# A change to a kernel

A Trainium2 kernel in Tile for eight cores. Each change is traced through the code before it is run; then its result is given, and at the end why.

## The inputs

From the reference program:

~~~python
kernel_name = 'mk_adaln_d1_jaxref_r8_b2a806'
~~~

The reference program's inputs, by name, type and shape, before any split over the cores:

~~~text
L0_attn_hidden_states: bfloat16 [2, 512, 512]
L0_attn_Wq: bfloat16 [512, 4096]
L0_attn_bq: bfloat16 [4096]
L0_attn_Wk: bfloat16 [512, 1024]
L0_attn_bk: bfloat16 [1024]
L0_attn_Wv: bfloat16 [512, 1024]
L0_attn_bv: bfloat16 [1024]
L0_attn_Wo: bfloat16 [4096, 512]
L0_attn_bo: bfloat16 [512]
L0_ffn_gate_w: bfloat16 [8, 512]
L0_ffn_base_w: bfloat16 [512, 512]
L0_ffn_base_b: bfloat16 [512]
L0_ffn_lora_A: bfloat16 [8, 16, 512]
L0_ffn_lora_B: bfloat16 [8, 512, 16]
L0_c: bfloat16 [2, 512]
L0_wmod: bfloat16 [512, 3072]
~~~

## The kernel

This version passes the check below.

~~~python
import contextlib
import numpy as np
import ml_dtypes
import concourse.bass as bass
import concourse.tile as tile
from concourse import mybir
from concourse.libnrt import (
    PhysicalAddress,
    get_dma_mask_from_physical,
    logical_to_physical_core_id,
)
BF = mybir.dt.bfloat16
F32 = mybir.dt.float32
ACTF = mybir.ActivationFunctionType
ALU = mybir.AluOpType
AX = mybir.AxisListType
ENG = mybir.EngineType
EPS = 1e-5
NH = 8
QS = 128.0 ** -0.5
BIG = 3.0e38
def input_shard_spec():
    hd = ("core_b", "hbm")
    return {
        "L0_attn_hidden_states": ("core_a", None, None),
        "L0_c": ("core_a", None),
        "L0_attn_Wq": (None, hd),
        "L0_attn_bq": (hd,),
        "L0_attn_Wk": (None, hd),
        "L0_attn_bk": (hd,),
        "L0_attn_Wv": (None, hd),
        "L0_attn_bv": (hd,),
        "L0_attn_Wo": (hd, None),
    }
def _tables():
    half = 64
    inv = 1.0 / 10000.0 ** (np.arange(half, dtype=np.float32) / half)
    ang = np.arange(512, dtype=np.float32)[None, :] * inv[:, None].astype(np.float32)
    c, s = np.cos(ang), np.sin(ang)
    bf = ml_dtypes.bfloat16
    ident = np.eye(128, dtype=np.float32)
    mask = np.where(np.arange(128)[None, :] <= np.arange(128)[:, None], 0.0, 1e30)
    cs = np.concatenate([np.concatenate([c, c]), np.concatenate([s, -s])], axis=1)
    mk = np.concatenate([np.zeros((128, 384)), mask], axis=1)
    return ident.astype(bf), cs.astype(bf), mk.astype(bf)
def kernel(tc, ins, outs):
    nc = tc.nc
    x, out = ins["L0_attn_hidden_states"], outs[0]
    ident_np, cs_np, mask_np = _tables()
    ident_d = nc.inline_tensor(ident_np, name="ident_d")
    cs_d = nc.inline_tensor(cs_np, name="cs_d")
    mask_d = nc.inline_tensor(mask_np, name="mask_d")
    with contextlib.ExitStack() as st:
        cst = st.enter_context(tc.sbuf_pool(name="cst", bufs=1))
        wk = st.enter_context(tc.sbuf_pool(name="wk", bufs=3))
        pw = st.enter_context(tc.sbuf_pool(name="pw", bufs=4))
        sm = st.enter_context(tc.sbuf_pool(name="sm", bufs=4))
        pss = st.enter_context(tc.psum_pool(name="pss", bufs=3))
        pst = st.enter_context(tc.psum_pool(name="pst", bufs=2))
        psa = st.enter_context(tc.psum_pool(name="psa", bufs=1))
        cpb = psa.tile([128, 512], F32, name="cpb")
        acc = [psa.tile([128, 2, 256], F32, name=f"acc{n}") for n in range(2)]
        def tp_half():
            return pst.tile([128, 512], BF, name="tp")
        pid = nc.sync.partition_id()
        xt = cst.tile([128, 4, 512], BF, name="xt")
        xi = x[0].rearrange("(i p) d -> p i d", p=128)
        c_rows = cst.tile([4, 128], BF, name="c_rows")
        ident = cst.tile([128, 128], BF, name="ident")
        wm1 = cst.tile([128, 4, 1024], BF, name="wm1")
        cs = cst.tile([128, 1024], BF, name="cs")
        maskt = cst.tile([128, 512], BF, name="maskt")
        wkt = cst.tile([128, 4, 256], BF, name="wkt")
        wqt = cst.tile([128, 4, 1024], BF, name="wqt")
        wvt = cst.tile([128, 4, 256], BF, name="wvt")
        b_rows = cst.tile([20, 128], BF, name="b_rows")
        wmod_v = ins["L0_wmod"].rearrange("(k p) n -> p k n", p=128)
        wq_v = ins["L0_attn_Wq"].rearrange("(k p) n -> p k n", p=128)
        nc.sync.dma_start(out=xt[:, 0, :], in_=xi[:, 0])
        nc.scalar.dma_start(out=c_rows[:], in_=ins["L0_c"][0].rearrange("(k p) -> k p", p=128))
        nc.scalar.dma_start(out=ident[:], in_=ident_d[:, :])
        nc.sync.dma_start(out=xt[:, 1, :], in_=xi[:, 1])
        nc.sync.dma_start(out=xt[:, 2:4, :], in_=xi[:, 2:4])
        nc.scalar.dma_start(out=wm1[:, :, 0:512], in_=wmod_v[:, :, 0:512])
        nc.sync.dma_start(out=wm1[:, :, 512:1024], in_=wmod_v[:, :, 512:1024])
        nc.sync.dma_start(out=wkt[:], in_=ins["L0_attn_Wk"].rearrange("(k p) n -> p k n", p=128))
        nc.sync.dma_start(out=wqt[:, :, 0:256], in_=wq_v[:, :, 0:256])
        nc.sync.dma_start(out=cs[:], in_=cs_d[:, :])
        nc.sync.dma_start(out=wvt[:], in_=ins["L0_attn_Wv"].rearrange("(k p) n -> p k n", p=128))
        for name, lo, n in (("L0_attn_bq", 0, 8), ("L0_attn_bk", 8, 2), ("L0_attn_bv", 10, 2),
                            ("L0_attn_bo", 12, 4), ("L0_ffn_base_b", 16, 4)):
            nc.gpsimd.dma_start(out=b_rows[lo:lo + n, :], in_=ins[name].rearrange("(k p) -> k p", p=128))
        nc.gpsimd.dma_start(out=maskt[:], in_=mask_d[:, :])
        nc.sync.dma_start(out=wqt[:, :, 256:1024], in_=wq_v[:, :, 256:1024])
        wot = cst.tile([128, 8, 512], BF, name="wot")
        nc.sync.dma_start(out=wot[:], in_=ins["L0_attn_Wo"].rearrange("(h p) n -> p h n", p=128))
        wm2 = cst.tile([128, 4, 2048], BF, name="wm2")
        nc.sync.dma_start(out=wm2[:], in_=wmod_v[:, :, 1024:3072])
        bw = cst.tile([128, 4, 512], BF, name="bw")
        nc.sync.dma_start(out=bw[:], in_=ins["L0_ffn_base_w"].rearrange("(o p) d -> p o d", p=128))
        la = cst.tile([128, 512], BF, name="la")
        nc.sync.dma_start(out=la[:], in_=ins["L0_ffn_lora_A"].rearrange("e r d -> (e r) d"))
        gw = cst.tile([8, 512], BF, name="gw")
        nc.sync.dma_start(out=gw[:], in_=ins["L0_ffn_gate_w"][:, :])
        lb = cst.tile([128, 4, 8, 16], BF, name="lb")
        for o in range(4):
            nc.sync.dma_start(out=lb[:, o], in_=ins["L0_ffn_lora_B"].rearrange("e (o p) r -> p o e r", p=128)[:, o])
        xo = cst.tile([128, 512], BF, name="xo")
        for g in range(2):
            nc.sync.dma_start(out=xo[g * 64:(g + 1) * 64, :],
                              in_=x[0, bass.ds((pid % 4) * 64 + (256 if g == 0 else 0), 64), :])
        C, S = cs[:, 0:512], cs[:, 512:1024]
        epst = cst.tile([128, 1], F32, name="epst")
        nc.vector.memset(epst[:], EPS)
        oneb = cst.tile([128, 128], BF, name="oneb")
        nc.vector.memset(oneb[:], 1.0 / 512.0)
        nc.scalar.preload_act_table_set("natural_log_exp_and_others")
        tx = [cst.tile([128, 4, 4, 64], BF, name=f"tx{g}") for g in range(2)]
        rx = [cst.tile([128, 4, 4, 64], BF, name=f"rx{g}") for g in range(2)]
        ysend = [cst.tile([64, 512], BF, name=f"ysend{g}") for g in range(2)]
        yall = [cst.tile([64, 8, 512], BF, name=f"yall{g}") for g in range(2)]
        ms = tc.manual_schedule()
        ms.__enter__()
        mv = cst.tile([128, 4, 2], F32, name="mv")
        rs = cst.tile([128, 4], F32, name="rs")
        silT = cst.tile([128, 4], BF, name="silT")
        xn = cst.tile([128, 4, 512], BF, name="xn")
        hT = cst.tile([128, 4, 512], BF, name="hT")
        def stats(i):
            stt = sm.tile([128, 6], F32, name="stt")
            nc.vector.bn_stats(stt[:], xt[:, i, :])
            nc.vector.bn_aggr(mv[:, i, :], stt[:])
        def rstd(i):
            nc.scalar.activation(rs[:, i:i + 2], mv[:, i:i + 2, 1], ACTF.Ln, bias=epst[:])
            nc.scalar.activation(rs[:, i:i + 2], rs[:, i:i + 2], ACTF.Exp, scale=-0.5)
        def norm(i):
            nc.vector.tensor_scalar(xn[:, i, :], xt[:, i, :], mv[:, i, 0:1], rs[:, i:i + 1],
                                    ALU.subtract, ALU.mult)
        def warm(n):
            for _ in range(n):
                nc.tensor.matmul(cpb[:, 0:128], lhsT=oneb[:], rhs=oneb[:], start=True, stop=True)
        hps = [pss.tile([128, 2, 512], BF, name="ps") for _ in range(2)]
        def xtrans(i):
            for k in range(4):
                nc.tensor.transpose(hps[k // 2][:, k % 2, i * 128:(i + 1) * 128],
                                    xn[:, i, k * 128:(k + 1) * 128], ident[:])
        warm(30)
        cT = tp_half()
        nc.tensor.transpose(cT[:, 0:4], c_rows[:], ident[0:4, 0:4])
        warm(16)
        e_c = sm.tile([128, 4], F32, name="e_c")
        nmr = cst.tile([128, 1], F32, name="nmr")
        nc.scalar.activation(e_c[:], cT[:, 0:4], ACTF.Exp, scale=-1.0)
        stats(0)
        stats(1)
        rstd(0)
        stats(2)
        stats(3)
        rstd(2)
        nc.vector.tensor_scalar_add(e_c[:], e_c[:], 1.0)
        nc.vector.reciprocal(e_c[:], e_c[:])
        nc.vector.tensor_tensor(silT[:], cT[:, 0:4], e_c[:], ALU.mult)
        norm(0)
        nc.vector.scalar_tensor_tensor(nmr[:], mv[:, 2, 0:1], -1.0, rs[:, 2:3], ALU.mult, ALU.mult)
        nc.scalar.activation(xn[:, 2, :], xt[:, 2, :], ACTF.Identity, bias=nmr[:], scale=rs[:, 2:3])
        norm(1)
        norm(3)
        warm(12)
        xtrans(0)
        xtrans(1)
        mod_ps = pss.tile([128, 8], F32, name="ps")
        for j in range(8):
            for k in range(4):
                nc.tensor.matmul(mod_ps[:, j:j + 1], lhsT=wm1[:, k, j * 128:(j + 1) * 128],
                                 rhs=silT[:, k:k + 1], start=(k == 0), stop=(k == 3))
        xtrans(3)
        xtrans(2)
        sa = cst.tile([128, 4], F32, name="sa")
        ca1 = cst.tile([128, 4], F32, name="ca1")
        nc.vector.tensor_copy(sa[:], mod_ps[:, 0:4])
        nc.vector.tensor_scalar_add(ca1[:], mod_ps[:, 4:8], 1.0)
        for k in range(4):
            tp = hps[k // 2][:, k % 2, :]
            if k < 2:
                nc.vector.tensor_scalar(hT[:, k, :], tp, ca1[:, k:k + 1], sa[:, k:k + 1], ALU.mult, ALU.add)
            else:
                nc.scalar.activation(hT[:, k, :], tp, ACTF.Identity, bias=sa[:, k:k + 1], scale=ca1[:, k:k + 1])
        bp = tp_half()
        nc.tensor.transpose(bp[:, 0:20], b_rows[:], ident[0:20, 0:20])
        bT = cst.tile([128, 20], F32, name="bT")
        nc.vector.tensor_copy(bT[:], bp[:, 0:20])
        bqs = cst.tile([128, 8], F32, name="bqs")
        nc.vector.tensor_scalar_mul(bqs[:], bT[:, 0:8], -QS)
        ms.__exit__(None, None, None)
        region = []
        def manual(*engines):
            if region:
                region.pop().__exit__(None, None, None)
            if engines:
                region.append(tc.manual_schedule(engines=set(engines)))
                region[0].__enter__()
        manual(ENG.PE, ENG.Pool)
        kr = cst.tile([128, 2, 512], BF, name="kr")
        qr = cst.tile([128, NH, 512], BF, name="qr")
        vt = cst.tile([128, 4, 2, 129], BF, name="vt")
        nc.gpsimd.memset(vt[:, :, :, 128:129], 1.0)
        def rope(dst, ps, bias, scale, fast):
            qb = wk.tile([128, 512], BF, name="qb")
            t1 = wk.tile([128, 512], BF, name="t1")
            t2 = wk.tile([128, 512], BF, name="t2")
            e = nc.vector if fast else nc.gpsimd
            def first():
                nc.scalar.activation(qb[:], ps, ACTF.Identity, bias=bias, scale=scale)
                e.tensor_tensor(t1[:], qb[:], C, ALU.mult)
            def second():
                nc.vector.tensor_tensor(t2[0:64, :], qb[64:128, :], S[64:128, :], ALU.mult)
                nc.vector.tensor_tensor(t2[64:128, :], qb[0:64, :], S[0:64, :], ALU.mult)
                e.tensor_tensor(dst, t1[:], t2[:], ALU.add)
            return [first, second]
        def proj(wt, col):
            ps = pss.tile([128, 512], F32, name="ps")
            for k in (0, 2, 1, 3):
                nc.tensor.matmul(ps[:], lhsT=wt[:, k, col:col + 128], rhs=hT[:, k, :],
                                 start=(k == 0), stop=(k == 3))
            return ps
        def proj_k(g, fast=False):
            ps = proj(wkt, g * 128)
            return rope(kr[:, g, :], ps[:], bT[:, 8 + g:9 + g], 1.0, fast)
        def proj_q(h, fast=False):
            ps = proj(wqt, h * 128)
            return rope(qr[:, h, :], ps[:], bqs[:, h:h + 1], -QS, fast)
        def proj_v(i2):
            ps = pss.tile([128, 512], F32, name="ps")
            for i in (2 * i2, 2 * i2 + 1):
                for k in range(4):
                    nc.tensor.matmul(ps[:, (i % 2) * 256:(i % 2 + 1) * 256],
                                     lhsT=hT[:, k, i * 128:(i + 1) * 128], rhs=wvt[:, k, :],
                                     start=(k == 0), stop=(k == 3))
            nc.scalar.copy(vt[:, 2 * i2:2 * i2 + 2, :, 0:128], ps[:].rearrange("p (i g n) -> p i g n", i=2, g=2))
        mdx = cst.tile([128, 16], F32, name="mdx")
        gb2 = cst.tile([128, 4], F32, name="gb2")
        gabo = cst.tile([128, 4], F32, name="gabo")
        gbb = cst.tile([128, 4], F32, name="gbb")
        bwT = cst.tile([128, 4, 512], BF, name="bwT")
        laT = cst.tile([128, 4, 128], BF, name="laT")
        gwT = cst.tile([128, 4, 8], BF, name="gwT")
        lbT = cst.tile([128, 512], BF, name="lbT")
        xr = cst.tile([128, 4, 128], F32, name="xr")
        xc = cst.tile([128, 4, 128], F32, name="xc")
        mp = cpb[:, 272:288]
        def mod2_mm(part):
            for j in range(part * 4, part * 4 + 4):
                for k in range(4):
                    nc.tensor.matmul(mp[:, j:j + 1], lhsT=wm2[:, k, j * 128:(j + 1) * 128],
                                     rhs=silT[:, k:k + 1], start=(k == 0), stop=(k == 3))
        def mod2():
            sg = sm.tile([128, 16], F32, name="sg")
            ab = sm.tile([128, 16], F32, name="ab")
            nc.vector.tensor_scalar(sg[:], mp, 0.0, 0.5, ALU.is_ge, ALU.subtract)
            nc.vector.tensor_scalar_mul(ab[:], mp, -1.0)
            nc.vector.tensor_tensor(ab[:], ab[:], mp, ALU.max)
            nc.vector.tensor_scalar(ab[:], ab[:], 0.25, 2.0, ALU.max, ALU.mult)
            nc.vector.tensor_tensor(mdx[:], ab[:], sg[:], ALU.mult)
            nc.vector.tensor_copy(mdx[:, 4:8], mp[:, 4:8])
            nc.vector.tensor_scalar_add(mdx[:, 8:12], mp[:, 8:12], 1.0)
            nc.vector.tensor_scalar_mul(gb2[:], mdx[:, 12:16], 2.0)
            nc.vector.tensor_tensor(gabo[:], mdx[:, 0:4], bT[:, 12:16], ALU.mult)
            nc.vector.tensor_tensor(gbb[:], mdx[:, 12:16], bT[:, 16:20], ALU.mult)
        def gb_fold(o):
            nc.vector.tensor_scalar_mul(bw[:, o, :], bw[:, o, :], mdx[:, 12 + o:13 + o])
            lbo = lb[:, o].rearrange("p e r -> p (e r)")
            nc.vector.tensor_scalar_mul(lbo, lbo, gb2[:, o:o + 1])
        later = []
        def const_tp():
            return pss.tile([128, 512], BF, name="ps")
        def const_bw(k):
            tp = const_tp()
            for o in range(4):
                nc.tensor.transpose(tp[:, o * 128:(o + 1) * 128], bw[:, o, k * 128:(k + 1) * 128], ident[:])
            later.append(lambda: nc.vector.tensor_copy(bwT[:, k, :], tp[:]))
        def const_lora():
            tp = pss.tile([128, 544], BF, name="ps")
            for k in range(4):
                nc.tensor.transpose(tp[:, k * 128:(k + 1) * 128], la[:, k * 128:(k + 1) * 128], ident[:])
                nc.tensor.transpose(tp[:, 512 + k * 8:520 + k * 8], gw[:, k * 128:(k + 1) * 128], ident[0:8, 0:8])
            def rest():
                nc.vector.tensor_copy(laT[:].rearrange("p k e -> p (k e)"), tp[:, 0:512])
                nc.vector.tensor_copy(gwT[:].rearrange("p k e -> p (k e)"), tp[:, 512:544])
            later.append(rest)
        def const_lb():
            tp = const_tp()
            for o in range(4):
                nc.tensor.transpose(tp[:, o * 128:(o + 1) * 128], lb[:, o].rearrange("p e r -> p (e r)"), ident[:])
            later.append(lambda: nc.vector.tensor_copy(lbT[:], tp[:]))
        def const_x():
            tp = const_tp()
            for k in range(4):
                nc.tensor.transpose(tp[:, k * 128:(k + 1) * 128], xo[:, k * 128:(k + 1) * 128], ident[:])
            def bc(col):
                return col[:].rearrange("p (k o) -> p k o", o=1).broadcast_to([128, 4, 128])
            def rest():
                nc.vector.tensor_tensor(xr[:], tp[:].rearrange("p (k t) -> p k t", k=4), bc(gabo), ALU.add)
                nc.gpsimd.tensor_tensor(xc[:], xr[:], bc(gbb), ALU.add)
            later.append(rest)
        class Unit:
            def __init__(self, h, tiles, grp):
                self.h, self.tiles, self.grp = h, tiles, grp
            def scores(self):
                h, g = self.h, self.h // 4
                n = len(self.tiles)
                self.off = [0] * n
                for a in range(1, n):
                    self.off[a] = self.off[a - 1] + (self.tiles[a - 1] + 1) * 128
                self.tot = self.off[-1] + (self.tiles[-1] + 1) * 128
                self.nm = sm.tile([128, 2], F32, name="nm")
                self.pr = pw.tile([128, 512], BF, name="pr")
                self.sp = pss.tile([128, 512], F32, name="ps")
                for a, i in enumerate(self.tiles):
                    L = (i + 1) * 128
                    nc.tensor.matmul(self.sp[:, self.off[a]:self.off[a] + L],
                                     lhsT=qr[:, h, i * 128:(i + 1) * 128], rhs=kr[:, g, 0:L],
                                     start=True, stop=True)
            def softmax(self):
                for a, i in enumerate(self.tiles):
                    L = (i + 1) * 128
                    s = self.sp[:, self.off[a]:self.off[a] + L]
                    nc.vector.tensor_tensor_reduce(s, s, maskt[:, 512 - L:512], 1.0, BIG, ALU.add, ALU.min,
                                                   self.nm[:, a:a + 1])
                for a, i in enumerate(self.tiles):
                    L = (i + 1) * 128
                    o = self.off[a]
                    nc.scalar.activation(self.pr[:, o:o + L], self.sp[:, o:o + L], ACTF.Exp, scale=-1.0,
                                         bias=self.nm[:, a:a + 1])
            def transp_mm(self):
                self.tp = pst.tile([128, 512], BF, name="tp")
                self.pt = pw.tile([128, 512], BF, name="pt")
                for j in range(self.tot // 128):
                    nc.tensor.transpose(self.tp[:, j * 128:(j + 1) * 128], self.pr[:, j * 128:(j + 1) * 128], ident[:])
            def transp_evac(self):
                nc.vector.tensor_copy(self.pt[:, 0:self.tot], self.tp[:, 0:self.tot])
            def pv(self):
                h, g = self.h, self.h // 4
                for a, i in enumerate(self.tiles):
                    cp = cpb[:, (i % 2) * 129:(i % 2 + 1) * 129]
                    for j in range(i + 1):
                        p0 = self.off[a] + j * 128
                        nc.tensor.matmul(cp, lhsT=self.pt[:, p0:p0 + 128], rhs=vt[:, j, g, :],
                                         start=(j == 0), stop=(j == i))
        ctx, cn = {}, {}
        def ctx_evac(u):
            c = wk.tile([128, 256], BF, name="cn")
            rl = sm.tile([128, 2], F32, name="rl")
            nc.vector.reciprocal(rl[:], cpb[:, 0:258].rearrange("p (i n) -> p i n", i=2)[:, :, 128])
            for i in range(2):
                nc.scalar.mul(c[:, i * 128:(i + 1) * 128], cpb[:, i * 129:i * 129 + 128], rl[:, i:i + 1])
            cn[u.h] = c
        def ctx_transp(u):
            g = u.h // 4
            tp = pst.tile([128, 512], BF, name="tp")
            for o in (0, 128):
                nc.tensor.transpose(tp[:, o:o + 128], cn[u.h][:, o:o + 128], ident[:])
            c = wk.tile([128, 256], BF, name="ctx")
            if u.grp:
                nc.vector.tensor_scalar_add(c[:], tp[:, 0:256], bT[:, 10 + g:11 + g])
            else:
                nc.scalar.activation(c[:], tp[:, 0:256], ACTF.Identity, bias=bT[:, 10 + g:11 + g])
            ctx[u.h] = c
        def wo(h):
            for n in range(4):
                nc.tensor.matmul(acc[n // 2][:, n % 2, :], lhsT=wot[:, h, n * 128:(n + 1) * 128], rhs=ctx[h][:],
                                 start=(h == 0 and n % 2 == 0), stop=(h == NH - 1 and n % 2 == 1))
        def acc_evac(g):
            for n in range(4):
                src = acc[n // 2][:, n % 2, :].rearrange("p (j t) -> p j t", j=4)
                if n < 2:
                    nc.scalar.activation(tx[g][:, :, n, :], src, ACTF.Copy, scale=mdx[:, n:n + 1])
                else:
                    nc.vector.tensor_scalar_mul(tx[g][:, :, n, :], src, mdx[:, n:n + 1])
        with tc.collective(replica_groups=[list(range(8))], sems=4,
                           shared_outs=[r[:] for r in rx] + [y[:] for y in yall]) as cc:
            def arms():
                for arm in tc.SwitchCoreId([ENG.Pool]):
                    chip = arm.logical - arm.logical % 8
                    yield arm, arm.logical % 8, [
                        logical_to_physical_core_id(chip + r, arm.node_id_4) for r in range(8)]
            def dst_of(arm, phys, ap, sem):
                pa = PhysicalAddress.from_phys(phys, node_id=arm.node_id_4)
                return bass.Dst(ap, rid=pa.rid, pnc=pa.pnc, write_sem=sem.sem)
            def exchange(g):
                for arm, me, phys in arms():
                    b, s = me // 4, me % 4
                    cc.remote_dma_fused([
                        bass.RemoteDMATransfer(
                            dma_engine_mask=0xF << (4 * (s ^ j)), src=tx[g][:, j],
                            dst=dst_of(arm, phys[4 * b + j], rx[g][:, s], cc.sems[g]))
                        for j in range(4)])
                cc.wait_inc(cc.sems[g], 16, acquire=[rx[g][:]])
            def send_y(g):
                for arm, me, phys in arms():
                    if me:
                        cc.remote_dma_fused([bass.RemoteDMATransfer(
                            dma_engine_mask=get_dma_mask_from_physical(phys[me], phys[0]), src=ysend[g][:],
                            dst=dst_of(arm, phys[0], yall[g][:, me], cc.sems[2 + g]))])
            def wait_y(g):
                for arm, me, phys in arms():
                    if not me:
                        cc.wait_inc(cc.sems[2 + g], sum(
                            get_dma_mask_from_physical(phys[r], phys[0]).bit_count() for r in range(1, 8)),
                            acquire=[yall[g][:]])
            def chain(g):
                tok = slice(g * 64, (g + 1) * 64)
                xp = pst.tile([128, 4, 64], F32, name="tp")
                for s in range(4):
                    nc.tensor.matmul(xp[:].rearrange("p k t -> p (k t)"), lhsT=ident[:],
                                     rhs=rx[g][:, s].rearrange("p k t -> p (k t)"), start=(s == 0), stop=(s == 3))
                x1 = sm.tile([128, 4, 64], BF, name="x1")
                nc.vector.tensor_tensor(x1[:], xp[:], xr[:, :, tok], ALU.add)
                sq = sm.tile([128, 4, 64], BF, name="sq")
                nc.vector.tensor_tensor(sq[:], x1[:], x1[:], ALU.mult)
                x1c = sm.tile([128, 4, 64], BF, name="x1c")
                yield
                stp = pst.tile([128, 2, 64], F32, name="tp")
                for k in range(4):
                    nc.tensor.matmul(stp[:, 0, :], lhsT=oneb[:], rhs=x1[:, k, :], start=(k == 0), stop=(k == 3))
                for k in range(4):
                    nc.tensor.matmul(stp[:, 1, :], lhsT=oneb[:], rhs=sq[:, k, :], start=(k == 0), stop=(k == 3))
                var = sm.tile([128, 64], F32, name="var")
                nc.scalar.activation(var[:], stp[:, 0, :], ACTF.Square)
                nc.vector.tensor_tensor(x1c[:], xp[:], xc[:, :, tok], ALU.add)
                nc.vector.tensor_tensor(var[:], stp[:, 1, :], var[:], ALU.subtract)
                nc.scalar.activation(var[:], var[:], ACTF.Ln, bias=epst[:])
                nc.scalar.activation(var[:], var[:], ACTF.Exp, scale=-0.5)
                u = sm.tile([128, 4, 64], F32, name="u")
                nc.vector.tensor_tensor(u[:], x1[:], stp[:, 0:1, :].broadcast_to([128, 4, 64]), ALU.subtract)
                nc.vector.tensor_tensor(u[:], u[:], var[:].rearrange("p (o t) -> p o t", o=1)
                                        .broadcast_to([128, 4, 64]), ALU.mult)
                h2 = sm.tile([128, 4, 64], BF, name="h2")
                for k in range(4):
                    if k % 2 == 0:
                        nc.vector.tensor_scalar(h2[:, k, :], u[:, k, :], mdx[:, 8 + k:9 + k], mdx[:, 4 + k:5 + k],
                                                ALU.mult, ALU.add)
                    else:
                        nc.scalar.activation(h2[:, k, :], u[:, k, :], ACTF.Identity, bias=mdx[:, 4 + k:5 + k],
                                             scale=mdx[:, 8 + k:9 + k])
                yield
                gp = pss.tile([128, 128], F32, name="ps")
                lgp, lowp = gp[0:64, 0:8], gp[:, 64:128]
                for k in range(4):
                    nc.tensor.matmul(lgp, lhsT=h2[:, k, :], rhs=gwT[:, k, :], start=(k == 0), stop=(k == 3))
                for k in range(4):
                    nc.tensor.matmul(lowp, lhsT=laT[:, k, :], rhs=h2[:, k, :], start=(k == 0), stop=(k == 3))
                def base():
                    yp = pss.tile([64, 512], F32, name="ps")
                    for k in range(4):
                        nc.tensor.matmul(yp[:], lhsT=h2[:, k, :], rhs=bwT[:, k, :], start=(k == 0), stop=False)
                    for k in range(4):
                        nc.tensor.matmul(yp[:, k * 128:(k + 1) * 128], lhsT=x1c[:, k, :], rhs=ident[:],
                                         start=False, stop=False)
                    return yp
                if g:
                    yp = base()
                m8 = sm.tile([64, 8], F32, name="m8")
                nc.vector.max(m8[:], lgp)
                nm1 = sm.tile([64, 1], F32, name="nm1")
                nc.vector.tensor_scalar_mul(nm1[:], m8[:, 0:1], -1.0)
                ex = sm.tile([64, 8], F32, name="ex")
                nc.scalar.activation(ex[:], lgp, ACTF.Exp, bias=nm1[:])
                low = sm.tile([128, 64], F32, name="low")
                nc.scalar.copy(low[:], lowp)
                wg = sm.tile([64, 8], F32, name="wg")
                ws = sm.tile([64, 1], F32, name="ws")
                nc.vector.scalar_tensor_tensor(wg[:], lgp, m8[:, 1:2], ex[:], ALU.is_ge, ALU.mult, accum_out=ws[:])
                nc.vector.reciprocal(ws[:], ws[:])
                wx = sm.tile([64, 8, 16], BF, name="wx")
                nc.vector.tensor_scalar_mul(wx[:], wg[:].rearrange("p (e o) -> p e o", o=1)
                                            .broadcast_to([64, 8, 16]), ws[:])
                yield
                tp = tp_half()
                nc.tensor.transpose(tp[:, 0:64], wx[:].rearrange("p e r -> p (e r)"), ident[0:64, 0:64])
                lw = sm.tile([128, 64], BF, name="lw")
                nc.vector.tensor_tensor(lw[:], tp[:, 0:64], low[:], ALU.mult)
                yield
                if not g:
                    yp = base()
                nc.tensor.matmul(yp[:], lhsT=lw[:], rhs=lbT[:], start=False, stop=True)
                nc.scalar.copy(ysend[g][:], yp[:])
                send_y(g)
            adds = []
            def flush():
                for f in list(adds):
                    f.pop(0)()
                    if not f:
                        adds.remove(f)
            adds.append(proj_k(0, True))
            flush()
            adds.append(proj_q(0, True))
            flush()
            adds.append(proj_k(1))
            flush()
            proj_v(0)
            adds.append(proj_q(1, True))
            flush()
            proj_v(1)
            adds.append(proj_q(2))
            flush()
            manual(ENG.PE, ENG.Pool, ENG.DVE, ENG.Activation)
            ua = [Unit(h, [i], 0) for h in range(NH) for i in (3, 2)]
            ub = [Unit(h, [1, 0], 1) for h in range(NH)]
            units = ua + ub
            NU = len(units)
            units[0].scores()
            chA = None
            for t in range(NU):
                if t == 2 * NH:
                    manual(ENG.PE, ENG.Pool)
                if t + 1 < NU:
                    units[t + 1].scores()
                if 2 <= t:
                    units[t - 2].transp_mm()
                if 3 <= t:
                    units[t - 3].pv()
                if 8 <= t < 12:
                    gb_fold(t - 8)
                if t == 10:
                    const_x()
                if t == 11:
                    const_lora()
                if 12 <= t < 16:
                    const_bw(t - 12)
                if t == 16:
                    const_lb()
                units[t].softmax()
                if 3 <= t and units[t - 3].tiles[0] != 3:
                    ctx_evac(units[t - 3])
                if 2 <= t:
                    units[t - 2].transp_evac()
                flush()
                if 4 <= t and units[t - 4].tiles[0] != 3:
                    ctx_transp(units[t - 4])
                while later:
                    later.pop(0)()
                if 6 <= t:
                    u = units[t - 6]
                    if u.tiles[0] != 3:
                        wo(u.h)
                        if u.h == NH - 1 and u.grp == 0:
                            acc_evac(0)
                            exchange(0)
                if t % 2 == 0 and t // 2 + 3 < NH:
                    adds.append(proj_q(t // 2 + 3))
                if 3 <= t < 7:
                    mod2_mm(t - 3)
                if t == 6:
                    later.append(mod2)
            ch = [chain(0), chain(1)]
            u = units[-6:]
            def tr(x):
                x.transp_mm()
                x.transp_evac()
            def pv(x):
                x.pv()
                ctx_evac(x)
            tr(u[4])
            pv(u[3])
            ctx_transp(u[2])
            wo(u[0].h)
            tr(u[5])
            wo(u[1].h)
            pv(u[4])
            ctx_transp(u[3])
            wo(u[2].h)
            pv(u[5])
            ctx_transp(u[4])
            wo(u[3].h)
            next(ch[0])
            ctx_transp(u[5])
            wo(u[4].h)
            next(ch[0])
            wo(u[5].h)
            acc_evac(1)
            exchange(1)
            next(ch[0])
            next(ch[1])
            next(ch[0])
            next(ch[1])
            next(ch[0], None)
            wait_y(0)
            for _ in ch[1]:
                pass
            wait_y(1)
        manual()
        ov = out.rearrange("b (g s p) d -> g p b s d", g=2, p=64)
        for arm in tc.SwitchCoreId([ENG.SP, ENG.Activation]):
            if arm.logical % 8 == 0:
                for g in range(2):
                    o = ov[1 - g]
                    nc.sync.dma_start(out=o[:, 0, 0], in_=ysend[g][:])
                    (nc.scalar if g else nc.sync).dma_start(out=o[:, 0, 1:4], in_=yall[g][:, 1:4])
                    nc.sync.dma_start(out=o[:, 1], in_=yall[g][:, 4:8])
~~~

## The check

Each version is built for the chip and then run in the instruction-level simulator with its race detector on. The run must end, and the outputs must be finite and agree with the reference within bounds. A version can fail by a data race, a semaphore race, a deadlock, NaN or inf, wrong values, a read of memory that it has not written, or a refusal by the build. The simulator fills memory that was never written with NaN and refuses most reads of bytes that still belong to an earlier tile. Tile gives a tile its slot at its first write; tiles of one tag take their slots in the order in which the code first writes them, while other ready work may be reordered; a deadlock over slots is found when the kernel is built.

## Change 1, to the kernel above

~~~diff
--- before.py
+++ after.py
@@ -284,8 +284,8 @@
                 nc.tensor.transpose(tp[:, k * 128:(k + 1) * 128], la[:, k * 128:(k + 1) * 128], ident[:])
                 nc.tensor.transpose(tp[:, 512 + k * 8:520 + k * 8], gw[:, k * 128:(k + 1) * 128], ident[0:8, 0:8])
             def rest():
-                nc.vector.tensor_copy(laT[:].rearrange("p k e -> p (k e)"), tp[:, 0:512])
-                nc.vector.tensor_copy(gwT[:].rearrange("p k e -> p (k e)"), tp[:, 512:544])
+                nc.scalar.copy(laT[:].rearrange("p k e -> p (k e)"), tp[:, 0:512])
+                nc.scalar.copy(gwT[:].rearrange("p k e -> p (k e)"), tp[:, 512:544])
             later.append(rest)
         def const_lb():
             tp = const_tp()
@@ -299,7 +299,9 @@
             def bc(col):
                 return col[:].rearrange("p (k o) -> p k o", o=1).broadcast_to([128, 4, 128])
             def rest():
-                nc.vector.tensor_tensor(xr[:], tp[:].rearrange("p (k t) -> p k t", k=4), bc(gabo), ALU.add)
+                for k in range(4):
+                    nc.scalar.activation(xr[:, k, :], tp[:, k * 128:(k + 1) * 128], ACTF.Identity,
+                                         bias=gabo[:, k:k + 1])
                 nc.gpsimd.tensor_tensor(xc[:], xr[:], bc(gbb), ALU.add)
             later.append(rest)
         class Unit:
@@ -376,7 +378,7 @@
                     nc.scalar.activation(tx[g][:, :, n, :], src, ACTF.Copy, scale=mdx[:, n:n + 1])
                 else:
                     nc.vector.tensor_scalar_mul(tx[g][:, :, n, :], src, mdx[:, n:n + 1])
-        with tc.collective(replica_groups=[list(range(8))], sems=4,
+        with tc.collective(replica_groups=[list(range(8))], sems=5,
                            shared_outs=[r[:] for r in rx] + [y[:] for y in yall]) as cc:
             def arms():
                 for arm in tc.SwitchCoreId([ENG.Pool]):
@@ -395,18 +397,20 @@
                             dst=dst_of(arm, phys[4 * b + j], rx[g][:, s], cc.sems[g]))
                         for j in range(4)])
                 cc.wait_inc(cc.sems[g], 16, acquire=[rx[g][:]])
+            def y_sem(g, me):
+                return cc.sems[2 + g + (me >= 4 and g)]
             def send_y(g):
                 for arm, me, phys in arms():
                     if me:
                         cc.remote_dma_fused([bass.RemoteDMATransfer(
                             dma_engine_mask=get_dma_mask_from_physical(phys[me], phys[0]), src=ysend[g][:],
-                            dst=dst_of(arm, phys[0], yall[g][:, me], cc.sems[2 + g]))])
-            def wait_y(g):
+                            dst=dst_of(arm, phys[0], yall[g][:, me], y_sem(g, me)))])
+            def wait_y(g, ranks=range(1, 8)):
                 for arm, me, phys in arms():
                     if not me:
-                        cc.wait_inc(cc.sems[2 + g], sum(
-                            get_dma_mask_from_physical(phys[r], phys[0]).bit_count() for r in range(1, 8)),
-                            acquire=[yall[g][:]])
+                        cc.wait_inc(y_sem(g, ranks[0]), sum(
+                            get_dma_mask_from_physical(phys[r], phys[0]).bit_count() for r in ranks),
+                            acquire=[yall[g][:, ranks[0]:ranks[-1] + 1]])
             def chain(g):
                 tok = slice(g * 64, (g + 1) * 64)
                 xp = pst.tile([128, 4, 64], F32, name="tp")
@@ -510,25 +514,24 @@
             NU = len(units)
             units[0].scores()
             chA = None
-            for t in range(NU):
-                if t == 2 * NH:
-                    manual(ENG.PE, ENG.Pool)
-                if t + 1 < NU:
-                    units[t + 1].scores()
+            def consts(t):
+                for o in {8: (0,), 9: (1, 2), 10: (3,)}.get(t, ()):
+                    gb_fold(o)
+                if t == 10:
+                    const_lora()
+                if 11 <= t < 15:
+                    const_bw(t - 11)
+                if t == 15:
+                    const_lb()
+                if t == 16:
+                    const_x()
+            def first_loop(t):
+                units[t + 1].scores()
                 if 2 <= t:
                     units[t - 2].transp_mm()
                 if 3 <= t:
                     units[t - 3].pv()
-                if 8 <= t < 12:
-                    gb_fold(t - 8)
-                if t == 10:
-                    const_x()
-                if t == 11:
-                    const_lora()
-                if 12 <= t < 16:
-                    const_bw(t - 12)
-                if t == 16:
-                    const_lb()
+                consts(t)
                 units[t].softmax()
                 if 3 <= t and units[t - 3].tiles[0] != 3:
                     ctx_evac(units[t - 3])
@@ -539,55 +542,85 @@
                     ctx_transp(units[t - 4])
                 while later:
                     later.pop(0)()
-                if 6 <= t:
-                    u = units[t - 6]
-                    if u.tiles[0] != 3:
-                        wo(u.h)
-                        if u.h == NH - 1 and u.grp == 0:
-                            acc_evac(0)
-                            exchange(0)
+                if 6 <= t and units[t - 6].tiles[0] != 3:
+                    wo(units[t - 6].h)
                 if t % 2 == 0 and t // 2 + 3 < NH:
                     adds.append(proj_q(t // 2 + 3))
                 if 3 <= t < 7:
                     mod2_mm(t - 3)
                 if t == 6:
                     later.append(mod2)
+            def second_loop(t):
+                if t + 1 < NU:
+                    units[t + 1].scores()
+                units[t - 2].transp_mm()
+                old = units[t - 3].grp == 0
+                if old:
+                    units[t - 3].pv()
+                consts(t)
+                if t >= 20:
+                    ctx_evac(units[t - 4])
+                units[t].softmax()
+                if old and units[t - 3].tiles[0] != 3:
+                    ctx_evac(units[t - 3])
+                units[t - 2].transp_evac()
+                while later:
+                    later.pop(0)()
+                c = units[t - 5] if t >= 21 else units[t - 4]
+                if t != 20 and c.tiles[0] != 3:
+                    ctx_transp(c)
+                u = units[t - 6]
+                if u.tiles[0] != 3:
+                    wo(u.h)
+                    if u.h == NH - 1 and u.grp == 0:
+                        acc_evac(0)
+                        exchange(0)
+                if not old:
+                    units[t - 3].pv()
+            for t in range(2 * NH):
+                first_loop(t)
+            for t in range(2 * NH, NU):
+                second_loop(t)
+            manual(ENG.PE, ENG.Pool)
             ch = [chain(0), chain(1)]
-            u = units[-6:]
+            u = units
             def tr(x):
                 x.transp_mm()
                 x.transp_evac()
-            def pv(x):
-                x.pv()
-                ctx_evac(x)
-            tr(u[4])
-            pv(u[3])
-            ctx_transp(u[2])
-            wo(u[0].h)
-            tr(u[5])
-            wo(u[1].h)
-            pv(u[4])
-            ctx_transp(u[3])
-            wo(u[2].h)
-            pv(u[5])
-            ctx_transp(u[4])
-            wo(u[3].h)
+            tr(u[22])
+            ctx_evac(u[20])
+            ctx_transp(u[19])
+            wo(u[18].h)
+            u[21].pv()
+            tr(u[23])
+            ctx_transp(u[20])
+            wo(u[19].h)
+            ctx_evac(u[21])
+            u[22].pv()
             next(ch[0])
-            ctx_transp(u[5])
-            wo(u[4].h)
+            ctx_transp(u[21])
+            wo(u[20].h)
+            ctx_evac(u[22])
+            u[23].pv()
             next(ch[0])
-            wo(u[5].h)
+            ctx_transp(u[22])
+            wo(u[21].h)
+            ctx_evac(u[23])
+            wo(u[22].h)
+            next(ch[0])
+            ctx_transp(u[23])
+            wo(u[23].h)
             acc_evac(1)
             exchange(1)
             next(ch[0])
+            next(ch[0], None)
             next(ch[1])
-            next(ch[0])
             next(ch[1])
-            next(ch[0], None)
             wait_y(0)
             for _ in ch[1]:
                 pass
-            wait_y(1)
+            wait_y(1, range(1, 4))
+            wait_y(1, range(4, 8))
         manual()
         ov = out.rearrange("b (g s p) d -> g p b s d", g=2, p=64)
         for arm in tc.SwitchCoreId([ENG.SP, ENG.Activation]):
~~~

### Trace

**Step 1. The diff, hunk by hunk.**
- `const_lora`: the two evacuations of `tp` into `laT`, `gwT` move from Vector to Scalar.
- `const_x`: one broadcast Vector add into `xr` becomes four Scalar `Identity` activations with bias `gabo[:, k:k+1]`.
- `sems=4` becomes `sems=5`.
- `y_sem` is new; `send_y` and `wait_y` use it; `wait_y` takes `ranks` and acquires a slice of `yall[g]`.
- `consts(t)`: folds at t=8,9,10, lora at 10, bw at 11–14, lb at 15, x at 16.
- The loop is split into `first_loop` (t=0..15) and `second_loop` (16..23). The switch to `manual(ENG.PE, ENG.Pool)` moves from t=16 to after t=23. The second loop defers `pv`, `ctx_evac` and `ctx_transp` for group 1 and drops `flush()`.
- The tail is rewritten on absolute indices; chain 0 ends before chain 1 starts; `wait_y(1)` is split in two.

**Step 2. Scalar evacuations.** `tp` is PSUM bf16 [128,544], 1088 bytes, inside one bank. The Trainium skill allows ScalarE to read PSUM at any dtype on element alignment. `laT` and `gwT` are SBUF. Legal.

In `const_x`, `xr[:, k, :]` is [128,128] F32, the source is `tp[:, k*128:(k+1)*128]`, and the bias is [128,1] F32. The old value was `tp[p,k,t] + gabo[p,k]`; the new one is the same. `gabo` is written in `mod2`, appended at t=6 and run in `later` at t=7, well before t=16. `xc` on Pool reads `xr` after all four writes by tracked dependency, and precedes `exchange(0)` at t=21 in Pool order.

**Step 3. Constant schedule.** Is any `bw` block transposed before it is scaled? `gb_fold(0)` runs at t=8, 1 and 2 at t=9, 3 at t=10; `const_bw(0)` comes at t=11. `lb` is folded by t=10 and transposed at 15. Each fold index appears once. `const_lora` at 10 reads only loaded inputs.

**Step 4. Slots of tag "ps" (3).** At t=8 the order is sp9, then proj_q(7), whose last use is the `first()` flushed at t=9. At t=9 sp10 takes sp8's slot. At t=10 sp11 takes sp9's slot, lora takes the projection's, and `later` empties lora in the same trip. At t=11 sp12 takes sp10's and bw takes lora's. At t=16 sp17 takes sp15's and const_x takes lb's, drained in the same trip. At most two scores and one other are live.

**Step 5. Dropped `flush()`.** Is a rope half left over? The last `proj_q` is appended at t=8 (8//2+3=7). Its halves run at t=9 and t=10. `adds` is empty at 16.

**Step 6. Second loop by hand; `cpb` is one buffer.**
- t=16: pv(13), const_x, ctx_evac(13).
- t=17: pv(14), ctx_transp(13), wo(11).
- t=18: pv(15), ctx_evac(15).
- t=19: `old` is False; ctx_transp(15), wo(13), pv(16).
- t=20: ctx_evac(16), transpose skipped, pv(17).
- t=21: ctx_evac(17), ctx_transp(16), wo(15), `acc_evac(0)`, `exchange(0)`, pv(18).
- t=22: ctx_evac(18), ctx_transp(17), wo(16), pv(19).
- t=23: no scores, transp_mm(21), ctx_evac(19), ctx_transp(18), wo(17), pv(20).

Every pv in group 1 follows the evacuation of its predecessor in code, so the tracked read-before-overwrite on `cpb` holds. The first group 1 pv, pv(16), follows ctx_evac(15).

Tail: ctx_evac(20), pv(21), ctx_evac(21), pv(22), ctx_evac(22), pv(23), ctx_evac(23). Transposes 19 to 23 and wo 18 to 23 each occur once, each after its producer. Nothing is skipped or doubled.

**Step 7. Names keyed by head.** Could `ctx[7]` or `cn[7]` be replaced too early? wo(15), head 7, reads the `ctx[7]` written at t=19; unit 23 writes head 7 only in the tail. wo(16) with `h == 0` starts `acc` at t=22, after `acc_evac(0)` was issued at t=21. The start rule on `n % 2 == 0` is unchanged.

**Step 8. Other rings.** "cn" has 3: at ctx_evac(18), cn16 was transposed at t=21, so only 17 and 18 live. "ctx" has 3: at most two live. "pt" has 4: pt(k) is written at k+2 and read at k+3. "pr" has 4: pr(k) is written at t=k and its last read is at k+2. These rings have room.

**Step 9. Manual order of Vector and Scalar in 16–23.** Does a cycle form? At t=20 Vector meets `reciprocal` for unit 16, waiting on pv(16), which precedes all t=20 PE work. pv(16) needs pt(16), evacuated at t=18. At t=21 Vector's half of `acc_evac(0)` waits on wo(15), which needs `ctx[7]` from t=19. No engine waits on something issued later.

**Step 10. Tag "tp" (2) around the chain.** `xp` is held from the first `next(ch[0])` until `x1c` in the second. Between them only ctx_transp(21) takes the other slot, freed by its Vector add; `stp` then takes it. ctx_transp(22) and (23) come after both can be released. Chain 1 starts after chain 0's last "tp". The Vector add waits only on PE work already issued.

**Step 11. Semaphores.** `y_sem(0, me)`: `me >= 4 and 0` gives False or 0, so index 2 for all. `y_sem(1, 1..3)` is 3; `y_sem(1, 4..7)` is 2+1+1=4. Five semaphores cover indices 0–4. `wait_y(0)` waits on index 2 for ranks 1–7; `wait_y(1, range(1,4))` on 3 for ranks 1–3; `range(4,8)` on 4 for 4–7. Each wait demands the full mask count of its senders, so no partial count satisfies it.

Acquired slices are 1:8, 1:4 and 4:8. The output reads `1:4` and `4:8`; slot 0 is never read. How the collective checks a partial acquire against `shared_outs` is not printed.

**Step 12. Cross-core order.** Pool meets `exchange(0)`, `exchange(1)`, `send_y(0)`, `wait_y(0)`, `send_y(1)`, then the last waits. PE's first chain piece needs only `exchange(0)`, whose inputs precede it on every core. `send_y(0)` follows `exchange(1)`, which depends on no y message. No cycle.

**Step 13. Weighing.** No fault was found. The riskiest new access is pv(16)–pv(23) overwriting `cpb` one trip later than before; it is closed by `ctx_evac(units[t - 4])` standing before `units[t - 3].pv()`. A smaller doubt is the sliced acquire, whose builder code is unseen. The forecast is that the version should pass.

Verdict before the run: it passes the check (chance of passing: 83 in 100).

### Result

The version passed the check.

## Why change 1 passed

A near version read memory that it had not written, or went out of bounds:

~~~text
concourse.bass_interp.WorkerFailure: Worker process crashed during simulation: 1 (exit code 1), 2 (exit code 1), 3 (exit code 1), 4 (exit code 1), 5 (exit code 1), 6 (exit code 1), 7 (exit code 1), 8 (exit code 1)
Worker 1 raised RuntimeError: Attempt to read data for sbuf tensor mdx_345 (id: 51) accessed memory that's uninitialized
(The other workers' errors are in this exception's `raised`, and on stderr.)
~~~

From that version to this one:

~~~diff
--- before.py
+++ after.py
@@ -516,6 +516,6 @@
             chA = None
             def consts(t):
-                if 7 <= t < 11:
-                    gb_fold(t - 7)
+                for o in {8: (0,), 9: (1, 2), 10: (3,)}.get(t, ()):
+                    gb_fold(o)
                 if t == 10:
                     const_lora()
~~~

The tightest place is the new `consts(t)`, which moves the folds. `gb_fold(o)` reads `mdx[:, 12 + o:13 + o]` and `gb2[:, o:o + 1]`, and `mod2` is the only writer of both. `mod2` is put on the list by `if t == 6: later.append(mod2)`, which stands after that trip's `while later: later.pop(0)()`. It therefore runs in the drain at t=7, and `consts(7)` stands before that drain. The earliest safe trip for a fold is t=8, and `{8: (0,), 9: (1, 2), 10: (3,)}` starts exactly there.

The near version had `if 7 <= t < 11: gb_fold(t - 7)`. Its `gb_fold(0)` in trip 7 came before `mod2` in the code, so no earlier write of `mdx` existed to depend on. That matches the message: a read of `mdx_345` that is "uninitialized". The order comes from the code, and the refusal from the simulator, which rejects a read of memory that was never written.

The kernel before the change was safe by the same margin, through `if 8 <= t < 12`. Doubling up at t=9 still ends the folds at t=10, before `const_bw(0)` at t=11.

On a chip. No chip run of this version is shown, and a pass in the simulator leaves that open.

The trace in hindsight. The forecast was right, but the margin that mattered was not tested. Step 3 asked only whether `bw` and `lb` are scaled before they are transposed; it never asked who writes `mdx` and `gb2` before `gb_fold` reads them. Step 2 had the needed fact, `mod2` running at t=7, and applied it to `gabo` alone.

Step 13 is false in "overwriting `cpb` one trip later than before". `pv(16)` ran at t=19 in the old loop through `units[t - 3].pv()`, and still does, now at the end of the trip; it is the evacuation that moved from t=19 to t=20.

Step 11 left open the check of sliced acquires; this run accepts them in the simulator, and the builder's code remains unseen.

Step 12 places the waits in Pool's order. Called as here, `cc.wait_inc` only declares that a count will come and holds no engine; the later reads and writes of the acquired slices wait for it. The step's finding of no cycle still stands.

To carry over. When a change moves a consumer to an earlier loop trip, find where its deferred producer is drained within the trip, and check every operand of the consumer against that point, not only the data it scales.
